# A change to a kernel

A Trainium2 kernel in Tile for eight cores. Each change is traced through the code before it is run; then its result is given, and at the end why.

## The inputs

From the reference program:

~~~python
kernel_name = 'mk_adj_preln_d1_adj_256_335a5b'
_drawn_inputs = setup_float32
def setup_float32(seed: int = 0):
    np.random.seed(seed)
    _w = jnp.asarray
    def _rec_inputs():
        import jax
        import jax.numpy as jnp
        _gk = jax.random.key(0)
        x = -0.000929 + 1 * jax.random.normal(jax.random.fold_in(_gk, 1), (8192, 256), jnp.float32)
        _a = jax.random.bernoulli(jax.random.fold_in(_gk, 2), 0.00390625, (8192, 8192))
        _a = jnp.logical_or(_a, jnp.eye(8192, dtype=bool))
        _af = _a.astype(jnp.float32)
        _af = _af * jax.random.uniform(jax.random.fold_in(_gk, 3), (8192, 8192), jnp.float32, 0.05, 1)
        adj = _af
        return x, adj
    x, adj = _rec_inputs()
    def _L0_gnn_setup():
        import jax, jax.numpy as jnp
        import numpy as np
        N = 4096
        IN = 256
        H = 8
        D = 32
        ALPHA = 0.2
        key = jax.random.key(0)
        ks = jax.random.split(key, 9)
        xav = lambda k, sh: jax.random.normal(k, sh, jnp.float32) * np.float32(np.sqrt(2.0 / (sh[0] + sh[-1])))
        return {'x': jax.random.normal(ks[0], (N, IN), jnp.float32), 'adj_matrix': jax.random.uniform(ks[1], (N, N), jnp.float32), 'W': xav(ks[2], (H * D, IN)), 'We': xav(ks[3], (H, 1)), 'be': jnp.zeros((H,), jnp.float32), 'a_src': xav(ks[4], (H, D)), 'a_dst': xav(ks[5], (H, D)), 'Wr': xav(ks[6], (H * D, IN)), 'br': jnp.zeros((H * D,), jnp.float32)}
    _L0_gnn_all = _L0_gnn_setup()
    _L0_gnn_in = {k: v for k, v in _L0_gnn_all.items() if k in ('W', 'We', 'be', 'a_src', 'a_dst', 'Wr', 'br', )}
    del _L0_gnn_all
    return {
        "x": x,
        "adj": adj,
        "L0_gnn_W": _L0_gnn_in["W"],
        "L0_gnn_We": _L0_gnn_in["We"],
        "L0_gnn_be": _L0_gnn_in["be"],
        "L0_gnn_a_src": _L0_gnn_in["a_src"],
        "L0_gnn_a_dst": _L0_gnn_in["a_dst"],
        "L0_gnn_Wr": _L0_gnn_in["Wr"],
        "L0_gnn_br": _L0_gnn_in["br"],
    }
def setup_float32(seed=0):
    import zlib
    import numpy as np
    out = dict(_drawn_inputs(seed))
    spreads = {'L0_gnn_be': (0.0, 0.8), 'L0_gnn_br': (0.0, 0.1)}
    factors = {'L0_gnn_We': 3.947, 'L0_gnn_a_src': 2.776}
    for name, (base, spread) in spreads.items():
        noise = np.random.default_rng([zlib.crc32(name.encode()), seed]).standard_normal(out[name].shape)
        drawn = base * np.exp(spread * noise) if base else spread * noise
        out[name] = jnp.asarray(drawn.astype(out[name].dtype))
    for name, factor in factors.items():
        out[name] = (out[name] * factor).astype(out[name].dtype)
    return out
def setup_inputs():
    return {k: jnp.asarray(v).astype(jnp.bfloat16) for k, v in setup_float32(0).items()}
~~~

## The kernel

This version passes the check below.

~~~python
import contextlib
import concourse.bass as bass
from concourse import mybir
BF = mybir.dt.bfloat16
F16 = mybir.dt.float16
F32 = mybir.dt.float32
U32 = mybir.dt.uint32
ACT = mybir.ActivationFunctionType
ALU = mybir.AluOpType
AX = mybir.AxisListType
NCORE = 8
N = 8192
R = N // NCORE
NT = R // 128
F = 256
H = 8
D = 32
FH = F + H
TW = FH
PW = F + 2 * H
NP = 32
GQ = 4
HP = NP // GQ
KR = 36
KL = 40
L = 54
KO = L - KR
CG = 18
NS = NP + KR
BIG = 1.0e30
FMIN = 1.17549435e-38
def input_shard_spec():
    return {
        "x": (("core_a", "core_b", "hbm"), None),
        "adj": (("core_a", "core_b", "hbm"), None),
    }
def kernel(tc, ins, outs):
    nc = tc.nc
    x, adj = ins["x"], ins["adj"]
    W, We, be = ins["L0_gnn_W"], ins["L0_gnn_We"], ins["L0_gnn_be"]
    a_src, a_dst = ins["L0_gnn_a_src"], ins["L0_gnn_a_dst"]
    Wr, br = ins["L0_gnn_Wr"], ins["L0_gnn_br"]
    out = outs[0]
    groups = [list(range(NCORE))]
    table = nc.dram_tensor("node_table", [N, TW], BF)
    oall = nc.dram_tensor("out_all", [NT, NCORE, 128, F], BF)
    xrd = nc.dram_tensor("residual", [NT, 128, F], F32)
    lbounce = nc.dram_tensor("lbounce", [NT, 128 * NP], F16)
    adjv = adj[:, :].rearrange("(t p) c -> p t c", p=128)
    es = contextlib.ExitStack()
    with es:
        cst = es.enter_context(tc.sbuf_pool(name="cst", bufs=1))
        pad = es.enter_context(tc.sbuf_pool(name="pad", bufs=2))
        pc = es.enter_context(tc.sbuf_pool(name="pc", bufs=2))
        pO = es.enter_context(tc.sbuf_pool(name="pO", bufs=1))
        ident = cst.tile([128, 128], BF, name="ident")
        nc.gpsimd.memset(ident[:], 0.0)
        nc.gpsimd.affine_select(out=ident[:], in_=ident[:], compare_op=ALU.not_equal, fill=1.0, base=0,
                                pattern=[[-1, 128]], channel_multiplier=1)
        hmask = cst.tile([128, 2, H], BF, name="hmask")
        nc.gpsimd.memset(hmask[:], 1.0)
        nc.gpsimd.affine_select(out=hmask[:], in_=hmask[:], compare_op=ALU.is_ge, fill=0.0, base=0,
                                pattern=[[128, 2], [-D, H]], channel_multiplier=1)
        nc.gpsimd.affine_select(out=hmask[:], in_=hmask[:], compare_op=ALU.is_ge, fill=0.0, base=D - 1,
                                pattern=[[-128, 2], [D, H]], channel_multiplier=-1)
        pks = []
        for hf in range(2):
            pk = cst.tile([128, 4096], U32, name=f"pk{hf}")
            nc.gpsimd.iota(pk[:], pattern=[[1024, 4], [1, 8], [8, 128]], base=hf * 4096, channel_multiplier=0)
            pks.append(pk)
        pcol_i = cst.tile([128, 2], mybir.dt.int32, name="pcol_i")
        nc.gpsimd.iota(pcol_i[:], pattern=[[1, 2]], base=0, channel_multiplier=8)
        pcol = cst.tile([128, 2], F32, name="pcol")
        nc.vector.tensor_copy(pcol[:], pcol_i[:])
        ones1 = cst.tile([1, 128], BF, name="ones1")
        nc.vector.memset(ones1[:], 1.0)
        s_sb = cst.tile([128, NT, H], F32, name="s_sb")
        T = cst.tile([128, NCORE, NT * TW], BF, name="T")
        w_f = cst.tile([128, H], F32, name="w_f")
        with tc.sbuf_pool(name="pa", bufs=1) as pa, tc.sbuf_pool(name="pa2", bufs=3) as pa2, \
                tc.psum_pool(name="ppa", bufs=2) as ppa:
            tb = pa.tile([128, NT, TW], BF, name="tb")
            xs = pa.tile([128, NT, F], BF, name="xs")
            xv = x[:, :].rearrange("(t p) f -> p t f", p=128)
            nc.sync.dma_start(out=xs[:, 0:4, :], in_=xv[:, 0:4, :])
            nc.sync.dma_start(out=xs[:, 4:8, :], in_=xv[:, 4:8, :])
            af = pa.tile([128, 2, 2], BF, name="af")
            nc.scalar.dma_start(out=af[:, 0, :], in_=a_dst[:, :].rearrange("(c q) d -> (q d) c", c=2))
            nc.scalar.dma_start(out=af[:, 1, :], in_=a_src[:, :].rearrange("(c q) d -> (q d) c", c=2))
            w_nat = pa.tile([128, 2, F], BF, name="w_nat")
            nc.sync.dma_start(out=w_nat[:], in_=W[:, :].rearrange("(c p) k -> p c k", p=128))
            wr_nat = pa.tile([128, 2, F], BF, name="wr_nat")
            nc.scalar.dma_start(out=wr_nat[:], in_=Wr[:, :].rearrange("(c p) k -> p c k", p=128))
            brow = pa.tile([1, PW + F], BF, name="brow")
            nc.vector.memset(brow[:], 0.0)
            nc.gpsimd.dma_start(out=brow[:, FH:PW], in_=be[:].unsqueeze(0))
            nc.gpsimd.dma_start(out=brow[:, PW:PW + F], in_=br[:].unsqueeze(0))
            w_bf = pa.tile([128, H], BF, name="w_bf")
            nc.gpsimd.dma_start(out=w_bf[:], in_=We[:, :].rearrange("h o -> o h").to_broadcast([128, H]))
            nc.vector.tensor_copy(w_f[:], w_bf[:])
            ablk = pa.tile([128, 2, 2, H], BF, name="ablk")
            for j in range(2):
                nc.vector.tensor_tensor(ablk[:, :, j, :], hmask[:], af[:, j, :].unsqueeze(2).to_broadcast([128, 2, H]),
                                        op=ALU.mult)
            mv = pa.tile([128, NT, 2], F32, name="mv")
            sd = pa.tile([128, NT], F32, name="sd")
            rs = pa.tile([128, NT], F32, name="rs")
            nb = pa.tile([128, NT], F32, name="nb")
            for q in range(2):
                qs = slice(4 * q, 4 * q + 4)
                for t in range(4 * q, 4 * q + 4):
                    st = pa2.tile([128, 6], F32, name="st")
                    nc.vector.bn_stats(st[:], xs[:, t, :])
                    nc.vector.bn_aggr(mv[:, t, :], st[:])
                nc.vector.tensor_scalar(sd[:, qs], mv[:, qs, 1], 1e-5, None, op0=ALU.add)
                nc.scalar.activation(sd[:, qs], sd[:, qs], ACT.Sqrt)
                nc.vector.reciprocal(rs[:, qs], sd[:, qs])
                nc.vector.scalar_tensor_tensor(nb[:, qs], mv[:, qs, 0], -1.0, rs[:, qs], op0=ALU.mult, op1=ALU.mult)
            wT = pa.tile([128, 2, PW + F], BF, name="wT")
            def weights(src, off):
                for kc in range(2):
                    pt = ppa.tile([128, 2, 128], BF, name="pt")
                    for oc in range(2):
                        nc.tensor.transpose(pt[:, oc, :], src[:, oc, kc * 128:(kc + 1) * 128], ident[:])
                    nc.vector.tensor_copy(wT[:, kc, off:off + F], pt[:].rearrange("p c k -> p (c k)"))
                    if off == 0:
                        pw = ppa.tile([128, 2 * H], F32, name="pw", bufs=1)
                        for oc in range(2):
                            nc.tensor.matmul(pw[:], w_nat[:, oc, kc * 128:(kc + 1) * 128],
                                             ablk[:, oc, :, :].rearrange("p j h -> p (j h)"),
                                             start=oc == 0, stop=oc == 1)
                        nc.vector.tensor_copy(wT[:, kc, F:F + 2 * H], pw[:])
            weights(w_nat, 0)
            yT = pa.tile([128, NT, 2, 128], BF, name="yT")
            tabv = table[:, :].rearrange("(r p t) c -> r p t c", r=NCORE, p=128)
            HT = NT // 2
            incs = []
            with tc.collective(replica_groups=groups, shared_outs=[table[:, :]], sems=1) as cc:
                (rv,) = cc.sems
                for t in range(NT):
                    y = pa2.tile([128, F], BF, name="y")
                    nc.scalar.activation(y[:], xs[:, t, :], ACT.Relu, bias=nb[:, t:t + 1], scale=rs[:, t:t + 1])
                    pt2 = ppa.tile([128, 2, 128], BF, name="pt")
                    for kc in range(2):
                        nc.tensor.transpose(pt2[:, kc, :], y[:, kc * 128:(kc + 1) * 128], ident[:])
                    nc.vector.tensor_copy(yT[:, t, :, :], pt2[:])
                    ph = ppa.tile([128, PW], F32, name="ph")
                    for kc in range(2):
                        nc.tensor.matmul(ph[:], yT[:, t, kc, :], wT[:, kc, 0:PW], start=kc == 0, stop=False)
                    nc.tensor.matmul(ph[:], ones1[:], brow[:, 0:PW], start=False, stop=True)
                    nc.scalar.copy(tb[:, t, 0:F], ph[:, 0:F])
                    nc.vector.tensor_scalar(tb[:, t, F:FH].bitcast(F16), ph[:, F:FH], -6.0e4, 6.0e4,
                                            op0=ALU.max, op1=ALU.min)
                    nc.vector.tensor_copy(s_sb[:, t, :], ph[:, FH:PW])
                    if t % HT == HT - 1:
                        incs.append(cc.remote_dma_broadcast_einops(
                            tabv[:, :, t + 1 - HT:t + 1, :].rearrange("r p t c -> r p (t c)"),
                            tb[:, t + 1 - HT:t + 1, :].rearrange("p t c -> p (t c)"),
                            remote_sem=rv, repeat="R p f -> S R p f"))
                cc.wait_inc(rv, sum(incs), acquire=[table[:, :]])
            weights(wr_nat, PW)
            for t in range(NT):
                pr = ppa.tile([128, F], F32, name="pr")
                for kc in range(2):
                    nc.tensor.matmul(pr[:], yT[:, t, kc, :], wT[:, kc, PW:PW + F], start=kc == 0, stop=False)
                nc.tensor.matmul(pr[:], ident[:], xs[:, t, :], start=False, stop=False)
                nc.tensor.matmul(pr[:], ones1[:], brow[:, PW:PW + F], start=False, stop=True)
                xq = pa2.tile([128, F], F32, name="xq")
                nc.scalar.copy(xq[:], pr[:])
                nc.scalar.dma_start(out=xrd[t, :, :], in_=xq[:])
        pG = es.enter_context(tc.sbuf_pool(name="pG", bufs=7))
        pD = es.enter_context(tc.sbuf_pool(name="pD", bufs=5))
        pM = es.enter_context(tc.sbuf_pool(name="pM", bufs=3))
        psG = es.enter_context(tc.psum_pool(name="psG", bufs=2))
        psA = es.enter_context(tc.psum_pool(name="psA", bufs=2))
        fl = cst.tile([128, 64 + CG + 1], F32, name="fl")
        nc.gpsimd.memset(fl[:], 0.0)
        def load(t, i):
            a_in = pad.tile([128, 2048], BF, name="a_in")
            nc.sync.dma_start(out=a_in[:], in_=adjv[:, t, i * 2048:(i + 1) * 2048])
            return a_in
        def pack(i, a_in, eng=None):
            hi = pks[i // 2][:].bitcast(BF).rearrange("p (c two) -> p c two", two=2)[:, (i % 2) * 2048:(i % 2 + 1) * 2048, 1]
            if eng is None:
                nc.scalar.activation(hi, a_in[:], ACT.Relu)
            else:
                eng.tensor_scalar(hi, a_in[:], 0.0, None, op0=ALU.max)
        def top(i, cands):
            pkf = pks[i // 2][:].bitcast(F32)
            for s in range(16):
                c0 = ((i % 2) * 16 + s) * 128
                nc.vector.max(cands[:, i * 16 + s, :], pkf[:, c0:c0 + 128])
        def merge(t, cands):
            sl = pc.tile([128, NP + KL], F32, name="sl", bufs=8)
            res = pc.tile([128, 168], F32, name="res")
            c4 = cands[:].rearrange("p (a b) k -> p a b k", b=2)
            nc.vector.tensor_tensor(sl[:, 0:NP], c4[:, :, 0, 0], c4[:, :, 1, 0], op=ALU.max)
            nc.vector.tensor_tensor(res[:, 0:32], c4[:, :, 0, 0], c4[:, :, 1, 0], op=ALU.min)
            nc.vector.tensor_copy(res[:, 32:160].rearrange("p (k s) -> p k s", k=2),
                                  cands[:].rearrange("p s k -> p k s")[:, 1:3, :])
            nc.vector.max(res[:, 160:168], cands[:, :, 3:8])
            for r in range(KL // 8):
                o = sl[:, NP + 8 * r:NP + 8 * r + 8]
                nc.vector.max(o, res[:])
                if r < KL // 8 - 1:
                    nc.vector.match_replace(res[:], o, res[:], 0.0)
            nc.vector.tensor_tensor(fl[:, 0:64], fl[:, 0:64], cands[:, :, 7], op=ALU.max)
            nc.vector.tensor_tensor(fl[:, 64:65], fl[:, 64:65], sl[:, NP + KR:NP + KR + 1], op=ALU.max)
            if t % 2:
                nc.vector.tensor_copy(res[:, 0:KR], sl[:, NP:NS][:, ::-1])
                nc.vector.tensor_copy(sl[:, NP:NS], res[:, 0:KR])
            av = sl[:].bitcast(BF).rearrange("p (k two) -> p k two", two=2)[:, 0:NS, 1]
            return sl, av
        def positions(t, sl):
            lu = pc.tile([128, NP], U32, name="lu")
            nc.vector.tensor_scalar(lu[:], sl[:, 0:NP].bitcast(U32), 0x3F9, None, op0=ALU.bitwise_and)
            lf = pc.tile([128, NP], F16, name="lf")
            nc.vector.tensor_copy(lf[:], lu[:])
            nc.scalar.dma_start(out=lbounce[t, :].rearrange("(g p s) -> p g s", g=GQ, p=128),
                                in_=lf[:].rearrange("p (g s) -> p g s", g=GQ))
        def gather_rows(idx):
            g = pD.tile([128, CG, TW], BF, name="GD")
            for k in range(CG):
                nc.gpsimd.indirect_dma_start(
                    out=g[:, k, :], out_offset=None, in_=table[:, :],
                    in_offset=bass.IndirectOffsetOnAxis(ap=idx[:, k:k + 1], axis=0))
            return g
        def gather_first(sl, av):
            ji = pc.tile([128, KR], U32, name="ji", bufs=8)
            nc.vector.tensor_scalar(ji[:], sl[:, NP:NS].bitcast(U32), 0x1FFF, None, op0=ALU.bitwise_and)
            jf = pc.tile([128, CG], F32, name="jf", bufs=4)
            nc.vector.scalar_tensor_tensor(jf[:], av[:, NP + KO:NS], 0.0, ji[:, KO:KR], op0=ALU.is_gt, op1=ALU.mult)
            return gather_rows(ji), jf
        def gather_rest(slB, avB, avA, jfA):
            ji = pc.tile([128, KR], U32, name="ji", bufs=8)
            nc.vector.tensor_scalar(ji[:], slB[:, NP:NS].bitcast(U32), 0x1FFF, None, op0=ALU.bitwise_and)
            jf = pc.tile([128, CG], F32, name="jf", bufs=4)
            nc.vector.scalar_tensor_tensor(jf[:], avB[:, NP:NP + CG], 0.0, ji[:, 0:CG], op0=ALU.is_gt, op1=ALU.mult)
            nc.vector.tensor_tensor(jf[:], jf[:], jfA[:], op=ALU.add)
            idx = pc.tile([128, CG], U32, name="idx", bufs=4)
            nc.vector.tensor_scalar(idx[:], jf[:], float(N - 1), None, op0=ALU.min)
            ov = pc.tile([128, CG], F32, name="ov")
            nc.vector.scalar_tensor_tensor(ov[:], avA[:, NP + KO:NS], 0.0, avB[:, NP:NP + CG], op0=ALU.is_gt, op1=ALU.mult)
            nc.vector.tensor_tensor(fl[:, 65:65 + CG], fl[:, 65:65 + CG], ov[:], op=ALU.max)
            return [gather_rows(idx), gather_rows(ji[:, CG:KR])]
        lists, gds, jfs = {}, {}, {}
        def finish_prep(t, cands):
            lists[t] = merge(t, cands)
            u = t // 2
            if t % 2 == 0:
                g0, jfs[u] = gather_first(*lists[t])
                gds[u] = [g0]
            else:
                gds[u] += gather_rest(*lists[t], lists[t - 1][1], jfs[u])
            positions(t, lists[t][0])
        def new_cands():
            return pc.tile([128, 64, 8], F32, name="cands", bufs=1)
        def prep(t, eng=None):
            cands = new_cands()
            for i in range(4):
                pack(i, load(t, i), eng)
                top(i, cands)
            finish_prep(t, cands)
        def score0(t):
            z = pc.tile([128, NS, H], F32, name="z")
            for h in range(H):
                nc.scalar.activation(z[:, :, h], lists[t][1], ACT.Identity, bias=s_sb[:, t, h:h + 1],
                                     scale=w_f[:, h:h + 1])
            return z
        def mask(t, z):
            mk = pc.tile([128, NS], F32, name="mk")
            nc.vector.tensor_scalar(mk[:], lists[t][1], 0.0, -BIG, op0=ALU.is_le, op1=ALU.mult)
            nc.vector.tensor_tensor(z[:], z[:], mk[:].unsqueeze(2).to_broadcast([128, NS, H]), op=ALU.add)
        def add_target(z, run):
            g, n, z0 = run
            nc.vector.tensor_tensor(z[:, z0:z0 + n, :], z[:, z0:z0 + n, :], g[:, 0:n, F:FH].bitcast(F16), op=ALU.add)
        def onehot_load(t, g):
            bc = pc.tile([128, 128 * HP], F16, name="bc", bufs=4)
            nc.sync.dma_start(out=bc[:], in_=lbounce[t, g * 128 * HP:(g + 1) * 128 * HP].unsqueeze(0)
                              .to_broadcast([128, 128 * HP]))
            return bc
        def onehot_mask(bc):
            oh = pc.tile([128, 2, 128 * HP], BF, name="oh", bufs=3)
            for b in range(2):
                nc.vector.tensor_scalar(oh[:, b, :], bc[:], pcol[:, b:b + 1], None, op0=ALU.is_equal)
            return oh
        def onehot_rows(oh, g):
            G = pG.tile([128, HP, TW], BF, name="G")
            ohv = oh[:].rearrange("p b (e s) -> p b e s", s=HP)
            for s2 in range(HP // 2):
                pg = psG.tile([128, 2, 512], F32, name="pg")
                for q in range(2):
                    s = 2 * s2 + q
                    for b in range(2):
                        blk = 2 * (g * HP + s) + b
                        nc.tensor.matmul(pg[:, q, 0:TW], ohv[:, b, :, s],
                                         T[:, blk // NT, (blk % NT) * TW:(blk % NT + 1) * TW],
                                         start=b == 0, stop=b == 1)
                nc.scalar.copy(G[:, 2 * s2:2 * s2 + 2, :], pg[:, :, 0:TW])
            return G
        def softmax_weights(z):
            nc.vector.scalar_tensor_tensor(z[:], z[:], 0.2, z[:], op0=ALU.mult, op1=ALU.max)
            nm = pc.tile([128, H], F32, name="nm")
            nc.vector.tensor_reduce(nm[:], z[:].rearrange("p k h -> p h k"), axis=AX.X, op=ALU.max, negate=True)
            P2 = pc.tile([128, NS, H, 2], BF, name="P2")
            for h in range(H):
                nc.scalar.activation(P2[:, :, h, :], z[:, :, h].unsqueeze(2).to_broadcast([128, NS, 2]), ACT.Exp,
                                     bias=nm[:, h:h + 1])
            return P2
        def weigh(P2, acc, run, shared):
            g, n, z0 = run
            step = 6 if shared else n
            for c0 in range(0, n, step):
                p2 = P2[:, z0 + c0:z0 + c0 + step, :, :]
                src = g[:, c0:c0 + step, :]
                if not shared:
                    dst = src
                else:
                    M = pM.tile([128, 6, FH], BF, name="M")
                    dst = M[:]
                v = lambda ap: ap[:, :, 0:F].rearrange("p k (h d two) -> p k h d two", h=H, two=2)
                nc.vector.tensor_tensor(v(dst), v(src),
                                        p2.unsqueeze(3).to_broadcast([128, step, H, D // 2, 2]), op=ALU.mult)
                nc.scalar.copy(dst[:, :, F:FH], p2[:, :, :, 0])
                for k in range(step):
                    nc.tensor.matmul(acc[:], ident[:], dst[:, k, 0:FH], start=z0 + c0 + k == 0,
                                     stop=z0 + c0 + k == NS - 1)
        def normalize(t, acc, xr):
            rl = pc.tile([128, H], F32, name="rl")
            nc.vector.reciprocal(rl[:], acc[:, F:FH])
            o1 = pO.tile([128, F], F32, name="o1")
            nc.vector.tensor_tensor(o1[:].rearrange("p (h d) -> p h d", h=H),
                                    acc[:, 0:F].rearrange("p (h d) -> p h d", h=H),
                                    rl[:].unsqueeze(2).to_broadcast([128, H, D]), op=ALU.mult)
            ot = pO.tile([128, F], BF, name="ot", bufs=2)
            nc.vector.tensor_tensor(ot[:], o1[:], xr[:], op=ALU.add)
            with tc.collective(replica_groups=groups, shared_outs=[oall[t, :, :, :]], sems=1) as cc:
                (rv,) = cc.sems
                inc = cc.remote_dma_broadcast_einops(oall[t, :, :, :], ot[:], remote_sem=rv, repeat="R p f -> S R p f")
                cc.wait_inc(rv, inc, acquire=[oall[t, :, :, :]])
        def store(t):
            nc.sync.dma_start(out=out[:, :].rearrange("(r t p) f -> t r p f", r=NCORE, p=128)[t, :, :, :],
                              in_=oall[t, :, :, :])
        prep(0, nc.gpsimd)
        prep(1)
        ET = mybir.EngineType
        def begin(t, g):
            return onehot_rows(onehot_mask(onehot_load(t, g)), g)
        def load_T(r):
            nc.sync.dma_start(out=T[:, r, :], in_=table[r * R:(r + 1) * R, :].rearrange("(p t) c -> p (t c)", p=128))
        with tc.manual_schedule(engines={ET.DVE, ET.Activation, ET.PE}):
            cands = new_cands()
            for i in range(4):
                a_in = load(2, i)
                pack(i, a_in)
                load_T(i)
                top(i, cands)
            finish_prep(2, cands)
            cands = new_cands()
            z = score0(0)
            for i in range(4):
                a_in = load(3, i)
                pack(i, a_in)
                load_T(4 + i)
                top(i, cands)
            finish_prep(3, cands)
            mask(0, z)
            Gs = [begin(0, g) for g in range(GQ)]
            for g in range(GQ):
                add_target(z, (Gs[g], HP, HP * g))
            a_ins = [load(4, 0), load(4, 1)]
            pack(0, a_ins[0])
            pack(1, a_ins[1])
            prev = None
            for t in range(NT):
                u = t + 4
                more, last = u < NT, t == NT - 1
                second = t % 2
                gd = gds[t // 2]
                runs = [(Gs[g], HP, HP * g) for g in range(GQ)]
                runs += [(gd[second], CG, NP), (gd[second + 1], CG, NP + CG)]
                xr = pO.tile([128, F], F32, name="xr", bufs=2)
                nc.sync.dma_start(out=xr[:], in_=xrd[t, :, :])
                if more:
                    a_ins = [load(u, 2), load(u, 3)]
                if t > 1:
                    store(t - 2)
                add_target(z, runs[4])
                add_target(z, runs[5])
                P2 = softmax_weights(z)
                nG = []
                if not last:
                    nG += [begin(t + 1, 0), begin(t + 1, 1)]
                if prev is not None:
                    normalize(*prev)
                if more:
                    cands = new_cands()
                    top(0, cands)
                    pack(2, a_ins[0])
                acc = psA.tile([128, FH], F32, name="acc")
                weigh(P2, acc, runs[0], False)
                weigh(P2, acc, runs[1], False)
                if not last:
                    nz = score0(t + 1)
                if more:
                    top(1, cands)
                    pack(3, a_ins[1])
                weigh(P2, acc, runs[2], False)
                weigh(P2, acc, runs[3], False)
                if not last:
                    nG += [begin(t + 1, 2), begin(t + 1, 3)]
                weigh(P2, acc, runs[4], False)
                if more:
                    top(2, cands)
                weigh(P2, acc, runs[5], second == 0)
                if more and u + 1 < NT:
                    a_ins = [load(u + 1, 0), load(u + 1, 1)]
                    pack(0, a_ins[0])
                    pack(1, a_ins[1])
                if not last:
                    mask(t + 1, nz)
                    for g in range(GQ):
                        add_target(nz, (nG[g], HP, HP * g))
                    z, Gs = nz, nG
                if more:
                    top(3, cands)
                    finish_prep(u, cands)
                prev = (t, acc, xr)
            normalize(*prev)
            store(NT - 2)
            store(NT - 1)
~~~

## The check

Each version is built for the chip and then run in the instruction-level simulator with its race detector on. The run must end, and the outputs must be finite and agree with the reference within bounds. A version can fail by a data race, a semaphore race, a deadlock, NaN or inf, wrong values, a read of memory that it has not written, or a refusal by the build. The simulator fills memory that was never written with NaN and refuses most reads of bytes that still belong to an earlier tile. Tile gives a tile its slot at its first write; tiles of one tag take their slots in the order in which the code first writes them, while other ready work may be reordered; a deadlock over slots is found when the kernel is built.

## Change 1, to the kernel above

~~~diff
--- before.py
+++ after.py
@@ -139,11 +139,11 @@
                 (rv,) = cc.sems
                 for t in range(NT):
                     y = pa2.tile([128, F], BF, name="y")
-                    nc.scalar.activation(y[:], xs[:, t, :], ACT.Relu, bias=nb[:, t:t + 1], scale=rs[:, t:t + 1])
+                    nc.vector.tensor_scalar(y[:], xs[:, t, :], rs[:, t:t + 1], nb[:, t:t + 1], op0=ALU.mult, op1=ALU.add)
                     pt2 = ppa.tile([128, 2, 128], BF, name="pt")
                     for kc in range(2):
                         nc.tensor.transpose(pt2[:, kc, :], y[:, kc * 128:(kc + 1) * 128], ident[:])
-                    nc.vector.tensor_copy(yT[:, t, :, :], pt2[:])
+                    nc.vector.tensor_scalar(yT[:, t, :, :], pt2[:], 0.0, None, op0=ALU.max)
                     ph = ppa.tile([128, PW], F32, name="ph")
                     for kc in range(2):
                         nc.tensor.matmul(ph[:], yT[:, t, kc, :], wT[:, kc, 0:PW], start=kc == 0, stop=False)
@@ -179,12 +179,12 @@
             a_in = pad.tile([128, 2048], BF, name="a_in")
             nc.sync.dma_start(out=a_in[:], in_=adjv[:, t, i * 2048:(i + 1) * 2048])
             return a_in
-        def pack(i, a_in, eng=None):
-            hi = pks[i // 2][:].bitcast(BF).rearrange("p (c two) -> p c two", two=2)[:, (i % 2) * 2048:(i % 2 + 1) * 2048, 1]
-            if eng is None:
-                nc.scalar.activation(hi, a_in[:], ACT.Relu)
-            else:
-                eng.tensor_scalar(hi, a_in[:], 0.0, None, op0=ALU.max)
+        def pack(i, a_in, pieces=1):
+            hi = pks[i // 2][:].bitcast(BF).rearrange("p (c two) -> p c two", two=2)[:, :, 1]
+            w = 2048 // pieces
+            for c0 in range(0, 2048, w):
+                h0 = (i % 2) * 2048 + c0
+                nc.scalar.activation(hi[:, h0:h0 + w], a_in[:, c0:c0 + w], ACT.Relu)
         def top(i, cands):
             pkf = pks[i // 2][:].bitcast(F32)
             for s in range(16):
@@ -255,10 +255,10 @@
             positions(t, lists[t][0])
         def new_cands():
             return pc.tile([128, 64, 8], F32, name="cands", bufs=1)
-        def prep(t, eng=None):
+        def prep(t):
             cands = new_cands()
             for i in range(4):
-                pack(i, load(t, i), eng)
+                pack(i, load(t, i), 2)
                 top(i, cands)
             finish_prep(t, cands)
         def score0(t):
@@ -280,7 +280,7 @@
                               .to_broadcast([128, 128 * HP]))
             return bc
         def onehot_mask(bc):
-            oh = pc.tile([128, 2, 128 * HP], BF, name="oh", bufs=3)
+            oh = pc.tile([128, 2, 128 * HP], BF, name="oh", bufs=4)
             for b in range(2):
                 nc.vector.tensor_scalar(oh[:, b, :], bc[:], pcol[:, b:b + 1], None, op0=ALU.is_equal)
             return oh
@@ -341,11 +341,11 @@
         def store(t):
             nc.sync.dma_start(out=out[:, :].rearrange("(r t p) f -> t r p f", r=NCORE, p=128)[t, :, :, :],
                               in_=oall[t, :, :, :])
-        prep(0, nc.gpsimd)
+        prep(0)
         prep(1)
         ET = mybir.EngineType
-        def begin(t, g):
-            return onehot_rows(onehot_mask(onehot_load(t, g)), g)
+        def masks(t):
+            return [onehot_mask(onehot_load(t, g)) for g in range(GQ)]
         def load_T(r):
             nc.sync.dma_start(out=T[:, r, :], in_=table[r * R:(r + 1) * R, :].rearrange("(p t) c -> p (t c)", p=128))
         with tc.manual_schedule(engines={ET.DVE, ET.Activation, ET.PE}):
@@ -356,16 +356,17 @@
                 load_T(i)
                 top(i, cands)
             finish_prep(2, cands)
+            z = score0(0)
+            mask(0, z)
+            ohs = masks(0)
+            Gs = [onehot_rows(ohs[g], g) for g in range(GQ)]
             cands = new_cands()
-            z = score0(0)
             for i in range(4):
                 a_in = load(3, i)
                 pack(i, a_in)
                 load_T(4 + i)
                 top(i, cands)
             finish_prep(3, cands)
-            mask(0, z)
-            Gs = [begin(0, g) for g in range(GQ)]
             for g in range(GQ):
                 add_target(z, (Gs[g], HP, HP * g))
             a_ins = [load(4, 0), load(4, 1)]
@@ -390,7 +391,8 @@
                 P2 = softmax_weights(z)
                 nG = []
                 if not last:
-                    nG += [begin(t + 1, 0), begin(t + 1, 1)]
+                    ohs = masks(t + 1)
+                    nG += [onehot_rows(ohs[0], 0), onehot_rows(ohs[1], 1)]
                 if prev is not None:
                     normalize(*prev)
                 if more:
@@ -408,7 +410,7 @@
                 weigh(P2, acc, runs[2], False)
                 weigh(P2, acc, runs[3], False)
                 if not last:
-                    nG += [begin(t + 1, 2), begin(t + 1, 3)]
+                    nG += [onehot_rows(ohs[2], 2), onehot_rows(ohs[3], 3)]
                 weigh(P2, acc, runs[4], False)
                 if more:
                     top(2, cands)
~~~

### Trace

1. Inventory, in the diff's order.
 - `y`: ACT Relu with scale and bias becomes a DVE `tensor_scalar` (mult, add); tag `y`, scalars `rs`, `nb`.
 - `yT`: the DVE copy out of PSUM tile `pt` becomes a max with 0.0.
 - `pack`: loses the `eng` argument, gains `pieces`; writes high halves of `pks`.
 - `prep`: packs on ACT in two pieces.
 - `oh`: bufs 3 becomes 4.
 - `begin` becomes `masks` plus separate `onehot_rows` calls.
 - Prologue: `score0(0)`, `mask(0, z)`, `masks(0)` and all four `onehot_rows` move ahead of the tile-3 loop, which holds `load_T(4 + i)`.
 - Main loop: four masks at once, rows in two pairs.

2. Does `y` still give the same `yT`? `y = x*rs + nb` is rounded to bf16 without Relu. The transpose moves bf16 values into a bf16 PSUM tile, and `op0=ALU.max` with 0.0 follows. Rounding and max with zero commute, so the values match up to the affine's rounding. `rs[:, t:t + 1]` and `nb[:, t:t + 1]` are both F32 [128,1] operands of one dtype, as the Trainium skill (VectorE, scalar operands) requires. The second instruction has one PSUM input and writes SBUF. `rs` and `nb` are written in the `q` loop beforehand. Legal and equivalent.

3. Does `pack` address the same words? With `pieces=2`, w = 1024. For i = 0, h0 = 0, 1024; for i = 1, h0 = 2048, 3072; i = 2 and 3 repeat these in `pks[1]`. Each writes `hi[:, h0:h0 + w]` from `a_in[:, c0:c0 + w]`, so 2048 words are covered exactly. The index in the low halves, from `iota`, is untouched. With `pieces=1`, one call has w = 2048, as before. No caller passes `eng` any more: `prep(0)`, `prep(1)`, and `pack(i, a_in)` in the schedule. Closed.

4. Does the fourth `oh` slot fit? One `oh` is 2*1024*2 = 4096 bytes. Per partition, with 32-byte padding:
 - cst: ident 256, hmask 32, pks 32768, pcol_i 32, pcol 32, ones1 256, s_sb 256, T 33792, w_f 32, fl 352: 67808.
 - pad: 8192.
 - pc: sl 2304, res 1344, lu 256, lf 128, ji 1280, jf 384, idx 384, ov 320, cands 2048, z 4352, mk 544, bc 8192, oh 16384, nm 64, P2 4352, rl 64: 42400.
 - pO 4096, pG 7*4224 = 29568, pD 5*9504 = 47520, pM 3*3168 = 9504.

 The total is 209088, against about 208 KiB = 212992 bytes usable (the Trainium skill, SBUF). Roughly 3.9 KB remains, so it fits.

5. Can the slots of `oh`, `bc`, `G` lock up in the loop? At t = 0, `masks(1)` needs four `oh` slots; those held `ohs` of tile 0, whose last readers are the prologue matmuls, earlier on PE. At t = 3, `masks(4)` needs the slots of tile 3's masks, read by `onehot_rows(ohs[2], 2)` and `onehot_rows(ohs[3], 3)` at t = 2, also earlier on PE. Those matmuls need `pg` slots freed by ACT copies, and `G` slots. Seven `G` slots hold four current tiles and two new ones; the next pair needs the seventh and the slot of `runs[0]`, and `weigh(P2, acc, runs[0], False)` precedes it. At t = 7, `last` is true and none are made. No cycle appears. Four `bc` slots are freed by DVE compares in the same order.

6. Are the lists ready for the earlier `masks(0)`? `lbounce[0]` is written by `positions(0, ...)` in `prep(0)`; `lists[0]` likewise. For `masks(t + 1)` at t = 3, `positions(4, ...)` ran inside `finish_prep(4, cands)` at t = 0. Both moved reads have their writers.

7. What does the moved `onehot_rows` read besides the masks? The right operand is `T[:, blk // NT, (blk % NT) * TW:(blk % NT + 1) * TW]`, with `blk = 2 * (g * HP + s) + b`, HP = 8, NT = 8.
 - g = 0: blk 0 to 15, so r = 0, 1.
 - g = 1: blk 16 to 31, r = 2, 3.
 - g = 2: blk 32 to 47, r = 4, 5.
 - g = 3: blk 48 to 63, r = 6, 7.

 Who writes these blocks first? In the tile-2 loop, `load_T(i)` with i = 0..3 writes r = 0..3. The only other writer is `load_T(4 + i)` in the tile-3 loop, writing r = 4..7. In the new order that loop stands after `Gs = [onehot_rows(ohs[g], g) for g in range(GQ)]`. The old code called `begin(0, g)` after both loops.

8. Could the scheduler run `load_T(4)` ahead of those matmuls and so rescue them? The dependencies follow the order in which the code writes the accesses: a read of `T[:, 4, :]` followed by a write makes the write wait for the read. Even if the DMA did run early, nothing would make the matmul wait for its data. PE is in the manual schedule, so it keeps the code's order. At g = 2, s = 0, b = 0, blk = 32, the matmul reads `T[:, 4, 0:264]` with no writer before it.

9. What lies in those bytes? `T` is a single tile of `cst` with bufs = 1, never rotated, and no memset touches it. Its first write is `load_T(0)`. Rows r = 4..7 are therefore unwritten, which the simulator holds as NaN. The one-hot matmul multiplies every one of its 128 rows, zero weights included, so unless the read itself is refused, NaN would reach `pg`, then `G` for g = 2 and 3, then `z` through `add_target(z, (Gs[g], HP, HP * g))`. All 16 such slots of tile 0 are involved on every core, whatever the data.

10. Remaining places. For g = 0, 1 the reads at r = 0..3 follow `load_T(0..3)` and are ordered by the tile's RAW edges. Later tiles t ≥ 1 read `T` after the tile-3 loop has loaded everything. Moving `score0(0)` and `mask(0, z)` earlier only needs `s_sb`, `w_f` and `lists[0]`, all written. The new `cands` after `Gs` has its single slot freed by `finish_prep(2, cands)`.

11. Weighing. Step 7 is certain on every schedule: half of `T` is read by tile 0's one-hot matmuls before any write. No build refusal or slot cycle was found to come ahead of it. The forecast is a read of never-written memory; the same event could instead be reported by its symptom, a NaN on the way, which is the second choice.

Verdict before the run: it reads memory that it has not written, or goes out of bounds (chance of passing: 2 in 100).

### Result

The version read memory that it had not written, or went out of bounds.

~~~text
concourse.bass_interp.WorkerFailure: Worker process crashed during simulation: 1 (exit code 1), 2 (exit code 1), 3 (exit code 1), 4 (exit code 1), 5 (exit code 1), 6 (exit code 1), 7 (exit code 1), 8 (exit code 1)
Worker 1 raised RuntimeError: Attempt to read data for sbuf tensor T_126 (id: 14) accessed memory that's uninitialized
(The other workers' errors are in this exception's `raised`, and on stderr.)
~~~

## Trying a fix

Step 7 found this fault: the uninitialized sbuf tensor `T_126` is likely `T`, whose blocks r = 4 to 7 the moved `onehot_rows(ohs[g], g)` reads for g = 2 and 3. All eight `load_T` calls must stand before `Gs`; the tile-2 loop already does, so the moved order stays.

~~~diff
--- before.py
+++ after.py
@@ -355,4 +355,5 @@
                 pack(i, a_in)
                 load_T(i)
+                load_T(4 + i)
                 top(i, cands)
             finish_prep(2, cands)
@@ -365,5 +366,4 @@
                 a_in = load(3, i)
                 pack(i, a_in)
-                load_T(4 + i)
                 top(i, cands)
             finish_prep(3, cands)
~~~

The tile-2 loop now writes r = 0 to 7, so every tile-0 matmul has a writer to wait for. The eight copies still go to disjoint columns of the one `T` and read `table` after its acquire, so no bytes and no slots are added. The remaining risk is a fault that the early stop hid, in the Relu moved to `yT` or in the four masks made at once; steps 2 and 5 hold for both. Chance of passing: 91 in 100.

The patched version passed the check.

The run confirms that no uninitialized read remains; the patched version was not run on a chip. The patch cures the fault and keeps the earlier `onehot_rows`. It gives up issuing r = 4..7 beside tile 3's loads. The try's "All eight `load_T` calls must stand before `Gs`" is too strict: r = 4, 5 need only precede g = 2's matmuls, and r = 6, 7 those of g = 3, so splitting the `Gs` line would also do.

## Why change 1 failed

The deciding rule comes from the code and the message: a read of a tile such as `T`, which this core's own DMAs fill, must follow a write of the same bytes in the order of the code, because here only an earlier write gives it something to wait for. Before the change, `begin(0, g)` stood after both loading loops, which protected these reads. A chip would be harmed too (not run): the matmuls would take whatever SBUF held instead of table rows.

The trace in hindsight. The forecast was right, and by the real cause: step 7 decided it. Step 1 is false in one entry: `score0(0)` already stood ahead of the tile-3 loop, and the change only puts it before `cands = new_cands()`; nothing turned on it. Step 4 is false in two entries: "ov 320" is 192 (two slots of 96 bytes), and "mk 544" is 576 (two slots of 288 bytes). So its pc sum of "42400" is 42304 and "209088" is 208992, leaving about 3,800 bytes of about 212,800; the conclusion that it fits stands. The result settles that no build refusal or slot cycle came first, and that the report is an uninitialized read, not a NaN symptom, which step 11 had left open. The patched version's pass shows that the moved Relu and the four masks made at once hid no second fault.

To carry over. When a read is moved ahead of other code, compute every block index it reads, and check that each block's first write stands before the new place, including writes tucked inside a loop that was passed.
